# A change to a kernel

A Trainium2 kernel in raw Bass. Each change is traced through the code before it is run; then its result is given, and at the end why.

## The inputs

From the reference program:

~~~python
kernel_name = 'mk_seq_preln_d1_jaxref_r4_7b0c52'
~~~

The reference program's inputs, by name, type and shape:

~~~text
L0_attn_x: float32 [2, 2048, 256]
L0_attn_Wq: float32 [256, 256]
L0_attn_Wk: float32 [256, 256]
L0_attn_Wv: float32 [256, 256]
L0_attn_Wb: float32 [256, 4]
L0_attn_conv_q: float32 [256, 1, 4]
L0_attn_conv_k: float32 [256, 1, 4]
L0_attn_conv_v: float32 [256, 1, 4]
L0_attn_g: float32 [64]
L0_attn_Wo: float32 [256, 256]
L0_ffn_centroids: float32 [8, 256]
L0_ffn_routing_bias: float32 [8]
L0_ffn_Wfc_r: float32 [8, 1024, 256]
L0_ffn_Wproj_r: float32 [8, 256, 1024]
L0_ffn_Wfc_sh: float32 [2, 1024, 256]
L0_ffn_Wproj_sh: float32 [2, 256, 1024]
~~~

## The kernel

This version passes the check below. Parts that the changes do not touch are left out, as marked.

~~~python
from contextlib import ExitStack
import numpy as np
import concourse.bass as bass
from concourse import mybir
ALU = mybir.AluOpType
ACT = mybir.ActivationFunctionType
F32 = mybir.dt.float32
F16 = mybir.dt.float16
I32 = mybir.dt.int32
AX_X = mybir.AxisListType.X
P = 128
BATCH, SEQ, D = 2, 2048, 256
TOK = BATCH * SEQ
NH, HD = 4, 64
CH = 64
TAPS = 4
EPS = 1e-5
DB = D // P
GRP = 512
GT = GRP // P
GROUPS = TOK // GRP
ROUNDS = GROUPS // BATCH
GCH = GRP // CH
LEVELS = 6
FF = 1024
FB = FF // P
N_SH, N_RT, TOPK = 2, 8, 2
SLOTS = N_SH + N_RT
PIECE = 1024
PIECES = 2 * DB * FF // PIECE
SH_PIECES = N_SH * PIECES
RT_PIECES = N_RT * PIECES
# ... lines 33 to 36 left out
PROJ_ORDER = (2, 3, 6, 7, 4, 5, 0, 1)
CONV_ORDER = (2, 3, 4, 5, 0, 1)
XT = 256
SLOTS_A = 16
XB = XT // P
X_TILES = TOK // XT
TTOK = TOK // P
FULL_TILES = TOK * TOPK // XT
PAIR_TILES = N_RT * P // XT
R_TILES = FULL_TILES + PAIR_TILES
IDX_COLS = R_TILES * XB
X_SCALE = 256.0
W_SCALE = 256.0
# ... lines 50 to 52 left out
FED = 7
# ... lines 54 to 57 left out
G_EARLY, G_ROUTED = FED, FED + EARLY
G_FINAL = G_ROUTED + R_TILES
U_EARLY, U_ROUTED = N_SH * FED, N_SH * (FED + EARLY)
# ... lines 61 to 78 stand in the diff
class Ring:
    def __init__(self, banks, fills, sem_full, sem_empty):
        self.banks, self.fills = banks, fills
        self.at = {name: i for i, (name, _) in enumerate(fills)}
        self.sem_full, self.sem_empty = sem_full, sem_empty
        self.count = {e: sum(o == e for _, o in fills) for e in sem_empty}
        self.rank = [sum(o == e for _, o in fills[:i]) for i, (_, e) in enumerate(fills)]
    def bank(self, name):
        return self.banks[self.at[name] % len(self.banks)]
    def full(self, n, name):
        return self.sem_full, n * len(self.fills) + self.at[name] + 1
    def empty(self, n, name):
        i = self.at[name]
        e = self.fills[i][1]
        return self.sem_empty[e], n * self.count[e] + self.rank[i] + 1
    def free(self, n, name):
        i = self.at[name]
        if i >= len(self.banks):
            return self.empty(n, self.fills[i - len(self.banks)][0])
        last = [k for k in range(len(self.fills)) if k % len(self.banks) == i % len(self.banks)][-1]
# ... lines 99 to 108 stand in the diff
BACK_FILLS = (
    [("Y1", "act"), ("Z1", "dve")]
    + [(f"{w}{s - (w == 'XT')}", "dve" if w == "Z" else "act") for s in range(2, LEVELS) for w in ("Y", "XT", "Z")]
)
TAIL_FILLS = (
# ... lines 114 to 120 left out
AHEAD_FILLS = [(f"xnT{d}", "dve") for d in range(DB)]
DOWN_SLOTS = {1: (0, 0), 3: (0, 1), 5: (1, 0), 6: (1, 1)}
UP_SLOT = SLOTS_A - 4 * N_SH
class Tile:
    def __init__(self, g, rows=None, k=None, half=None):
        self.g, self.rows, self.k, self.half = g, rows, k, half
# ... lines 127 to 136 left out
    def turn(self):
# ... lines 138 to 156 left out
def early_tile(v):
    return Tile(G_EARLY + v, REST_ROWS[v])
# ... lines 159 to 165 left out
def late_units(eng, turn, up, down, between=None, spare=None, looped=L_TILES):
    units = [(early_tile(v), e) for v in range(EARLY) for e in range(N_SH)]
    units += [(routed_tile(i), 0) for i in range(L_TILES)]
    base = N_SH * EARLY
    def step(k):
        if k + 1 < len(units):
            up(*units[k + 1])
        if k + 2 < len(units) and units[k + 2][1] == 0:
            turn(units[k + 2][0])
        down(*units[k])
        if spare and k + 1 < len(LOADS):
            spare(k + 1)
        if between:
            between(k)
    turn(units[0][0])
    up(*units[0])
    if spare:
        spare(0)
    for k in range(base + PEELED):
        step(k)
    pairs = (looped - 2 - PEELED) // 2
    with eng.Fori(PEELED // 2, PEELED // 2 + pairs) as k:
        for j in range(2):
            up(looped_tile(k, j + 1), 0)
            turn(looped_tile(k, j + 2))
            down(looped_tile(k, j), 0)
    for k in range(base + PEELED + 2 * pairs, len(units)):
        step(k)
# ... lines 194 to 197 left out
for _v in range(FINAL):
    COMBOS += [("acc", PER_FINAL * _v + q) for q in range(PER_FINAL)]
    COMBOS += [("own", _v, c) for c in range(XB)]
# ... lines 201 to 211 stand in the diff
                extra(slot, t)
SPLIT_AT = [(8, 1), (9, 1), (13, 1), (14, 1), (8, 2), (9, 2), (13, 2), (14, 2)]
def build(nc, x, w_proj, conv_w, g_col, w_o, cent, bias, w_ffn,
          ident, lvl_masks, eye2, head_sel, head_ones, block_tri, row_iota, tile_iota, pref, lane_iota, col_iota, tok_base, part_iota, out):
    ctx = ExitStack()
    with ctx:
        def sb(name, shape, dt=F32):
# ... lines 219 to 224 left out
        ys_d = nc.dram_tensor("ys_d", (R_TILES * XT, D), F32).ap()
        W = sb("W", [P, SLOTS * PIECES, 2, PIECE], F16)
        arena = W[:, N_SH * PIECES:, :, :].rearrange("p a b c -> p (a b c)").bitcast(F32)
        late_room = sb("late_room", [P, 8192])
        arena_used = [0]
        def early(*shape):
            n = int(np.prod(shape))
            assert arena_used[0] + n <= N_RT * PIECES * PIECE, (arena_used, n)
            a = arena[:, arena_used[0]:arena_used[0] + n]
            arena_used[0] += n
            if len(shape) == 1:
                return a
            names = "abcd"[:len(shape)]
            return a.rearrange(f"p ({' '.join(names)}) -> p {' '.join(names)}",
                               **{k: s for k, s in zip(names[1:], shape[1:])})
        idt = sb("idt", [P, P])
        wstage = sb("wstage", [P, 2, PIECE])
        logits = sb("logits", [P, TTOK, N_RT])
        def carve(room, start, shape, dt=F32):
            n = int(np.prod(shape)) // (2 if dt == F16 else 1)
            a = room[:, start:start + n]
            a = a.bitcast(dt) if dt != F32 else a
            if len(shape) > 1:
                names = "abcd"[:len(shape)]
                a = a.rearrange(f"p ({' '.join(names)}) -> p {' '.join(names)}",
                                **{k: z for k, z in zip(names[1:], shape[1:])})
            return a, start + n
        late = 0
        xg, bt, yo, xs, hs = [], [], [], [], []
        for tiles, shape, dt in ((xg, (XB, D), F32), (bt, (XB, D), F32), (yo, (XB, D), F32),
                                 (xs, (2, DB, XT), F16), (hs, (2, FB, XT), F16)):
            for _ in range(2):
                tile, late = carve(late_room[:], late, shape, dt)
                tiles.append(tile)
# ... lines 259 to 279 stand in the diff
        eid = sb("eid", [P, XB * L_TILES], I32)
        pos_i = sb("pos_i", [P, 2, TTOK], I32)
        lane = sb("lane", [P, 2, TTOK], I32)
        col = sb("col", [P, 2, TTOK], I32)
# ... lines 284 to 286 left out
        at = 0
        acc, yrow = [], []
        for _ in range(ACCS):
            tile, at = carve(arena, at, (D,))
            acc.append(tile)
        for _ in range(YROWS):
            tile, at = carve(arena, at, (TOPK, D))
# ... lines 294 to 296 left out
        xnT = early(DB * GRP).bitcast(F16).rearrange("p (a d t) -> p a d t", a=2, d=DB)
        kr_room = early(GT * D)
        Kr = kr_room.rearrange("p (d t) -> p d t", d=DB)
        xn = kr_room.rearrange("p (k d) -> p k d", k=GT)
        KbT = early(DB, GRP)
        sqK = KbT
# ... lines 303 to 311 stand in the diff
            rooms.append(early(*shape))
        wo = early(DB, D)
        cen = early(DB, N_RT)
# ... lines 315 to 322 left out
        xl, _ = carve(late_room[:], 0, (GT, D))
# ... lines 324 to 348 left out
        rstd2 = early(GT)
        nmr2 = early(GT)
# ... lines 351 to 356 stand in the diff
        wo_scaled = sem("wo_scaled")
        xl_in = [sem(f"xl_in{b}") for b in range(BATCH)]
# ... lines 359 to 362 left out
        xn_ready = sem("xn_ready")
# ... lines 364 to 367 left out
        xnT_high = sem("xnT_high")
# ... lines 369 to 380 left out
        rnorm = sem("rnorm")
# ... lines 382 to 407 left out
        route_in = sem("route_in")
# ... lines 409 to 421 left out
        rw_high = sem("rw_high")
        rw_low = sem("rw_low")
        scored = sem("scored")
        route = sem("route")
        mask_ready = sem("mask_ready")
        ranked = sem("ranked")
        picked = sem("picked")
        tops_ready = sem("tops_ready")
        routed = sem("routed")
        lanes_hot = sem("lanes_hot")
        cols_hot = sem("cols_hot")
        cols_tagged = sem("cols_tagged")
        table_done = sem("table_done")
        idx_ready = sem("idx_ready")
# ... lines 436 to 443 left out
        fr = Ring([ps[:, b, :] for b in (0, 1)], FRONT_FILLS, sem("front_full"),
                  {"act": sem("front_act"), "dve": sem("front_dve")})
        bk = Ring([ps[:, b, :] for b in (2, 3)], BACK_FILLS, sem("back_full"),
                  {"act": sem("back_act"), "dve": sem("back_dve")})
        tl = Ring([ps[:, b, :] for b in (4, 7)], TAIL_FILLS, sem("tail_full"),
                  {"act": sem("tail_act"), "dve": sem("tail_dve")})
        ah = Ring([ps[:, 7, :]], AHEAD_FILLS, sem("ahead_full"), {"dve": sem("ahead_dve")})
# ... lines 451 to 482 left out
        def _(sp):
# ... lines 484 to 513 left out
            def load_tile(t):
                if t.turn >= 2:
                    sp.wait_ge(x_turned, t.turn - 1)
                sp.dma_start(xg[t.par], rows_of(x2n_d, t.rows)).then_inc(x_loaded[t.par], 16)
# ... lines 518 to 520 left out
            def load_piece(p):
                if p >= 2:
                    sp.wait_ge(rw_low, p - 1)
                else:
                    sp.wait_ge(w_split, SH_PIECES)
                src = w_ffn[SH_PIECES + p:SH_PIECES + p + 1].rearrange("a p n -> p (a n)")
                sp.dma_start(wstage[:, p % 2, :], src).then_inc(rw_in[p % 2], 16)
            PIECES_AT = {(6, 0): range(0, 4), (6, 1): range(4, 7), (6, 2): range(7, 8), (6, 3): range(8, 9),
                         (7, 0): range(9, 12), (7, 1): range(12, 15), (7, 2): range(15, 16)}
            for n in range(GROUPS):
                b = n % BATCH
# ... lines 532 to 537 stand in the diff
                    load_piece(p)
                if 0 <= n - 2 < FED:
# ... lines 540 to 542 left out
                sp.wait_ge(x2n_ready, GT * (n + 1))
                sp.dma_start(tokens(x2n_d, n), x2n).then_inc(tokens_out[b], 16)
# ... lines 545 to 548 left out
                sp.wait_ge(base_ready, n + 1)
                sp.dma_start(tokens(base_d, n), xr).then_inc(tokens_out[b], 16)
                for p in PIECES_AT.get((n, 3), ()):
# ... lines 552 to 566 stand in the diff
            load_base(early_tile(1))
            def load_before(k):
                for p in range(EP + 2 + sum(LOADS[:k + 1]), min(EP + 2 + sum(LOADS[:k + 2]), RT_PIECES)):
# ... lines 570 to 580 left out
            def store_routed(t):
                sp.wait_ge(y_out, t.unit() + 1)
                dst = ys_d[bass.ds(t.i * XT, XT), :].rearrange("(k p) d -> p k d", p=P)
# ... lines 584 to 622 left out
        def _(pool):
# ... lines 624 to 664 left out
            def ahead(slot, n, b):
# ... lines 666 to 673 left out
            def gather_static(i):
                t = routed_tile(i)
                pool.wait_ge(x_turned, t.turn - 1)
                for c in range(XB):
                    gather(t, c, idx[:, XB * i + c:XB * i + c + 1])
            def gather_looped(k, j):
                t = looped_tile(k, j)
                pool.wait_ge(x_turned, t.turn - 1)
                pool.tensor_copy(gath[:, j, :], idx[:, bass.ds(t.i * XB, XB)]).then_inc(gath_copied, 1)
                settled(pool, gath_copied, t.i - (PEELED - 1))
# ... lines 684 to 693 stand in the diff
                gather_static(i)
            pairs = (R_TILES - 2 - PEELED) // 2
# ... lines 696 to 700 left out
            def load_final(q):
                t = routed_tile(R_TILES + q)
                pool.wait_ge(x_turned, t.turn - 1)
# ... lines 704 to 724 left out
        def _(act):
# ... lines 726 to 732 left out
            def front(slot, n, b):
                def silu(m):
                    i = CONV_ORDER.index(m)
                    act.wait_ge(conv_step, 3 * DB * (TAPS - 1) * n + (TAPS - 1) * (i + 1))
                    at = conv_at(m, b)
                    act.activation(at, at, ACT.Silu).then_inc(silu_done, 1)
                    if m in (2, 3):
                        act.wait_ge(silu_done, 3 * DB * n + i + 1)
                        act.activation(sqK[:, m - DB], at, ACT.Square).then_inc(squares, 1)
                def project(m):
                    act.wait_ge(*fr.full(n, f"proj{m}"))
                    act.activation(pre[:, m, TAPS - 1:], fr.bank(f"proj{m}"), ACT.Copy,
                                   scale=1.0 / (X_SCALE * W_SCALE)).then_inc(pre_ready, 1)
                    act.activation(conv_at(m, b), fr.bank(f"proj{m}"), ACT.Copy,
                                   scale=cw_down[:, m:m + 1]).then_inc(fr.empty(n, f"proj{m}")[0], 1)
                def gate(d):
                    act.wait_ge(*fr.full(n, f"proj{3 * DB + d}"))
                    act.activation(th[b][:, d], fr.bank(f"proj{3 * DB + d}"), ACT.Tanh,
                                   scale=0.5 / (X_SCALE * W_SCALE)).then_inc(fr.empty(n, f"proj{3 * DB + d}")[0], 1)
# ... lines 752 to 757 left out
                if slot == 1:
                    if n >= 2:
                        act.wait_ge(*tl.empty(n - 2, f"ZK{DB - 1}"))
                    gate(0)
                if slot == 2:
# ... lines 763 to 776 stand in the diff
                    project(0)
                    silu(4)
                if slot == 6:
                    project(1)
# ... lines 781 to 803 left out
            def back(slot, n, b):
# ... lines 805 to 809 left out
            def tail(slot, n, b):
# ... lines 811 to 822 left out
                if slot == 11:
# ... lines 824 to 827 left out
                    for k in range(GT):
                        act.activation(x2n[:, k], xr[:, k], ACT.Identity, bias=nmr2[:, k:k + 1],
                                       scale=rstd2[:, k:k + 1]).then_inc(x2n_ready, 1)
                if slot == 13:
                    for d in range(DB):
                        put(tl, n, f"x2nT{d}", x2nT[:, d])
                if slot == 14 and n < FED:
                    act.wait_ge(*tl.empty(n, f"x2nT{DB - 1}"))
                    if n >= 2:
# ... lines 837 to 843 stand in the diff
                        act.wait_ge(*ah.full(n - 1, "xnT1"))
# ... lines 845 to 854 stand in the diff
                               scale=1.0 / (X_SCALE * W_SCALE)).then_inc(gelu_done, 1)
            def high(n, b, c):
                act.wait_ge(gelu_done, 4 * n + c + 1)
                act.activation(hs[b][:, 0, 2 * c:2 * c + 2].rearrange("p f t -> p (f t)"), up_bank(n, c),
                               ACT.Copy, scale=H_SCALE).then_inc(h_high, 1)
            def up_piece(slot, n, b):
# ... lines 861 to 867 left out
            def split_piece(slot, t):
                for p in range(SH_PIECES):
                    if (slot, t) == SPLIT_AT[p]:
                        act.wait_ge(w_in[p % 2], 16 * (p // 2 + 1))
                        act.activation(piece(p, 0), wstage[:, p % 2:p % 2 + 1, :], ACT.Copy, scale=W_SCALE).then_inc(w_high, 1)
            def split_high(p):
                act.wait_ge(rw_in[p % 2], 16 * (p // 2 + 1))
                if p == 0:
                    act.wait_ge(*fr.full(GROUPS - 1, "X"))
                    act.wait_ge(edges_kept, 2 * GROUPS)
                if p == EP // 2:
                    act.wait_ge(*bk.full(GROUPS - 1, f"Z{LEVELS - 1}"))
                    act.wait_ge(tt_ready, GROUPS)
                    act.wait_ge(masked, (LEVELS - 1) * GROUPS)
# ... lines 882 to 895 stand in the diff
                    act.wait_ge(route, 1)
                    act.activation(scr["bl"], scr["z"], ACT.Sigmoid).then_inc(scored, 1)
            run_attention(front, back, tail, ahead, up=up_piece, extra=extras)
            def x_high_half(t):
                act.wait_ge(x_turned, t.turn + 1)
                act.wait_ge(up_done, 4 * (t.unit() - (1 if t.routed else N_SH)))
                act.activation(xs[t.par][:, 0].rearrange("p d t -> p (d t)"), turn_bank, ACT.Copy,
                               scale=X_SCALE).then_inc(x_high, 1)
# ... lines 904 to 923 left out
        def _(pe):
# ... lines 925 to 935 left out
            def turn_back(ring, n, name, src, d):
                by_tile(ring, n, name, lambda to, k: pe.transpose(to, src[:, k, d * P:(d + 1) * P], idt[:]))
            def turn_out(ring, n, name, src, h):
                to = fill(ring, n, name)
                for k in range(2):
                    for d in range(DB):
                        last = pe.transpose(to[:, k * D + d * P:k * D + (d + 1) * P],
                                            src[:, d, (2 * h + k) * P:(2 * h + k + 1) * P], idt[:])
                last.then_inc(ring.sem_full, 1)
            def head_sums(dst, src):
                for k in range(GT):
                    for d in range(DB):
                        at = k * NH + d * (P // HD)
# ... lines 949 to 951 left out
            def front(slot, n, b):
                def project(m):
                    to = fill(fr, n, f"proj{m}")
                    parts = [(d, hw, hx) for d in range(DB) for hw, hx in ((0, 0), (0, 1), (1, 0))]
                    for q, (d, hw, hx) in enumerate(parts):
                        last = pe.matmul(to, wp[:, hw, d, m * P:(m + 1) * P], xnT[:, hx, d],
                                         start=(q == 0), stop=(q == len(parts) - 1))
                    last.then_inc(fr.sem_full, 1)
                if slot == 0:
                    if not n:
                        pe.wait_ge(wp_low, DB + 1)
                    for d in range(DB):
                        pe.wait_ge(*ah.empty(n, f"xnT{d}"))
                    project(2)
                    project(3)
# ... lines 967 to 981 stand in the diff
                        turn_back(fr, n, f"KT{d}", Kt[b], d)
# ... lines 983 to 1001 left out
            def back(slot, n, b):
# ... lines 1003 to 1018 left out
            def tail(slot, n, b):
# ... lines 1020 to 1057 left out
                if slot == 14:
                    for d in range(DB):
                        pe.wait_ge(*tl.empty(n, f"x2nT{d}"))
# ... lines 1061 to 1065 left out
                    last.then_inc(tl.sem_full, 1)
            def ahead(slot, n, b):
                if slot == 10:
# ... lines 1069 to 1076 stand in the diff
                    parts = [(d, hw, hx) for d in range(DB) for hw, hx in ((0, 0), (0, 1), (1, 0))]
                    for q, (d, hw, hx) in enumerate(parts):
# ... lines 1079 to 1097 left out
            def up_piece(slot, n, b):
# ... lines 1099 to 1110 left out
            def down_piece(slot, n, b):
# ... lines 1112 to 1118 left out
            def rank_rows():
                pe.wait_ge(kept, 1)
                pe.wait_ge(mask_ready, 1)
                maskf = scr["mask"].rearrange("p t e -> p (t e)")
# ... lines 1123 to 1138 stand in the diff
                if not isinstance(t.g, int) or t.turn:
                    pe.wait_ge(x_low, t.turn)
                for d in range(DB):
                    for c in range(XB):
                        last = pe.transpose(turn_bank[:, d * XT + c * P:d * XT + (c + 1) * P],
                                            xg[t.par][:, c, d * P:(d + 1) * P], idt[:])
                last.then_inc(x_turned, 1)
            def slot_of(t, e):
# ... lines 1147 to 1152 stand in the diff
                n = t.unit(e)
                if t.routed and isinstance(t.g, int) and t.i == 0:
# ... lines 1155 to 1160 stand in the diff
                    if paired(t):
                        up_pair(n, c, slots, xs[t.par])
                    else:
# ... lines 1164 to 1179 stand in the diff
            dve.wait_ge(const_in, CONSTS_IN)
            for d in range(DB):
                dve.tensor_scalar(wo[:, d], wo[:, d], gcol[:, d:d + 1], None, ALU.mult).then_inc(wo_scaled, 1)
            dve.tensor_scalar(cw_down, cw[:, :, TAPS - 1], 1.0 / (X_SCALE * W_SCALE), None, ALU.mult).then_inc(wp_low, 1)
            for a in range(DB):
                dve.wait_ge(wp_high, a + 1)
                dve.scalar_tensor_tensor(wp[:, 1, a], wp_stage[:, a], W_SCALE, wp[:, 0, a],
                                         ALU.mult, ALU.subtract).then_inc(wp_low, 1)
# ... lines 1188 to 1197 left out
            def by_head(a):
                return a.unsqueeze(2).to_broadcast([P, a.shape[-1], HD])
            def heads(a):
                return a.rearrange("p k (h e) -> p (k h) e", h=NH)
            def bank_heads(a):
                return a.rearrange("p (g e) -> p g e", e=HD)
            def front(slot, n, b):
                def convolve(m):
                    i = CONV_ORDER.index(m)
                    at = 3 * DB * (TAPS - 1) * n + (TAPS - 1) * i
                    dve.wait_ge(*fr.empty(n, f"proj{m}"))
                    if i == 0:
                        dve.wait_ge(hist_saved, n + 1)
                    for t in range(TAPS - 1):
                        if t:
# ... lines 1213 to 1231 stand in the diff
                if slot == 8:
                    dve.wait_ge(*fr.empty(n, f"proj{PROJ - 1}"))
# ... lines 1234 to 1252 left out
            def back(slot, n, b):
# ... lines 1254 to 1261 left out
            def tail(slot, n, b):
# ... lines 1263 to 1334 left out
                if slot == 8:
                    dve.wait_ge(xr_in[b], 16 * (it + 1))
                    for h in range(2):
                        name = f"attn{h}"
                        dve.wait_ge(*tl.full(n, name))
                        part = xr[:, 2 * h:2 * h + 2].rearrange("p k d -> p (k d)")
# ... lines 1341 to 1347 left out
                if slot == 14:
                    dve.wait_ge(*tl.full(n, "logits"))
                    at = b * (TTOK // BATCH) + GT * it
                    dve.tensor_copy(logits[:, at:at + GT, :],
                                    tl.bank("logits")[:, 0:GT * N_RT].rearrange("p (k e) -> p k e", e=N_RT)).then_inc(tl.empty(n, "logits")[0], 1)
                    if n < FED:
                        dve.wait_ge(fed_high, n + 1)
                        dve.scalar_tensor_tensor(xs[n % 2][:, 1], x2nT[:, :, 0:XT], X_SCALE, xs[n % 2][:, 0],
                                                 ALU.mult, ALU.subtract).then_inc(fed_low, 1)
            def ahead(slot, n, b):
                if slot == 3:
                    dve.wait_ge(xl_in[b], 16 * (n // BATCH + 1))
                    layer_stats(n, xl, bn, mv, rstd, stats)
# ... lines 1361 to 1371 stand in the diff
                dve.scalar_tensor_tensor(lo, up_bank(n, c), H_SCALE, hi, ALU.mult, ALU.subtract).then_inc(h_low, 1)
            def y_shared(t, e):
# ... lines 1374 to 1384 left out
            def up_piece(slot, n, b):
# ... lines 1386 to 1388 left out
            def down_piece(slot, n, b):
# ... lines 1390 to 1399 left out
            def then(ins, s=route):
                step[0] += 1
                ins.then_inc(route, 1)
                dve.wait_ge(route, step[0])
# ... lines 1404 to 1411 left out
                then(dve.tensor_reduce(r["mx"], r["tmp"], AX_X, ALU.max))
# ... lines 1413 to 1415 left out
            def router(part):
# ... lines 1417 to 1427 left out
                if part == 1:
# ... lines 1429 to 1433 left out
                    then(dve.tensor_tensor(r["cmp"], whole, steps, ALU.is_gt))
                    then(dve.tensor_reduce(r["nb"], r["cmp"], AX_X, ALU.add))
                    then(dve.tensor_scalar(r["used"], r["nb"], float(XT), None, ALU.mult))
                    then(dve.tensor_tensor(r["half"], r["inc"][:, TTOK - 1, :], r["used"], ALU.is_gt))
                    full, halves = r["ends"][:, 0:N_RT], r["ends"][:, N_RT:2 * N_RT]
                    then(dve.tensor_tensor_scan(r["tb"], r["onec"][:, 0:N_RT], r["nb"], 0.0, ALU.mult, ALU.add))
                    then(dve.tensor_tensor_scan(halves, r["onec"][:, 0:N_RT], r["half"], 0.0, ALU.mult, ALU.add))
                    then(dve.tensor_scalar(full, r["tb"], float(XB), None, ALU.mult))
                    then(dve.tensor_scalar(r["first"], r["tb"][:, N_RT - 1:N_RT], float(FULL_TILES), float(XB), ALU.max, ALU.mult))
                    then(dve.tensor_scalar(halves, halves, r["first"], None, ALU.add))
# ... lines 1444 to 1454 left out
                if part == 2:
                    for c, hot in enumerate(("oh1", "oh2")):
                        then(dve.tensor_tensor(r["tmp"], r[hot], r["pos"], ALU.mult))
                        then(dve.tensor_reduce(r["p12"][:, c], r["tmp"], AX_X, ALU.add))
                    then(dve.tensor_scalar(pos_i[:], r["p12"], -1.0, float(IDX_COLS * P - 1), ALU.mult, ALU.add))
                    then(dve.tensor_scalar(lane[:], pos_i[:], P - 1, None, ALU.bitwise_and))
                    then(dve.tensor_copy(r["lanef"], lane[:]))
# ... lines 1462 to 1477 stand in the diff
                if part == 5:
                    units = r["tc"].unsqueeze(2).to_broadcast([P, IDX_COLS, 2 * N_RT])
                    ends = r["ends"].unsqueeze(1).to_broadcast([P, IDX_COLS, 2 * N_RT])
                    then(dve.tensor_tensor(r["cmpt"], ends, units, ALU.is_le))
                    then(dve.tensor_reduce(r["es"], r["cmpt"], AX_X, ALU.add))
                    then(dve.tensor_tensor(r["behind"], r["first"].to_broadcast([P, IDX_COLS]), r["tc"], ALU.is_le))
                    then(dve.scalar_tensor_tensor(r["es"], r["behind"], -float(N_RT), r["es"], ALU.mult, ALU.add))
                    then(dve.tensor_scalar(r["es"], r["es"], float(N_RT - 1), None, ALU.min))
                    dve.tensor_scalar(eid[:, 0:IDX_COLS], r["es"], float(PIECES), float(SH_PIECES), ALU.mult, ALU.add).then_inc(routed, 1)
                    for e in range(N_SH):
                        own = eid[:, IDX_COLS:XB * L_TILES].rearrange("p (v e c) -> p v e c", e=N_SH, c=XB)[:, :, e]
# ... lines 1489 to 1495 stand in the diff
                        then(dve.tensor_tensor(r["tmp"], r[hot], r["sc"], ALU.mult))
                        then(dve.tensor_reduce(r["s12"][:, c], r["tmp"], AX_X, ALU.add))
                    dve.tensor_tensor(score_diff[:], r["s12"][:, 0], r["s12"][:, 1], ALU.subtract).then_inc(picked, 1)
            def split_low(p):
                dve.wait_ge(rw_high, p + 1)
                dve.scalar_tensor_tensor(piece(SH_PIECES + p, 1), wstage[:, p % 2:p % 2 + 1, :], W_SCALE,
                                         piece(SH_PIECES + p, 0), ALU.mult, ALU.subtract).then_inc(rw_low, 1)
            def extras(slot, t):
# ... lines 1504 to 1511 stand in the diff
                hi, lo = (xs[t.par][:, q].rearrange("p d t -> p (d t)") for q in range(2))
                dve.scalar_tensor_tensor(lo, turn_bank, X_SCALE, hi, ALU.mult, ALU.subtract).then_inc(x_low, 1)
            def unit_of(t, e):
                n, b = t.unit(e), t.unit_par(e)
# ... lines 1516 to 1521 stand in the diff
                combo, slot = COMBOS[k], k % YROWS
                dve.wait_ge(y_in[slot], 16 * TOPK * (k // YROWS + 1))
# ... lines 1524 to 1529 left out
                for c in range(TOPK):
                    if c:
                        dve.wait_ge(combined, TOPK * k + c)
# ... lines 1533 to 1564 left out
    heads = (i[:, None] // HD == i[None, :] // HD).astype(np.float32)
# ... lines 1566 to 1571 left out
    before = np.stack([(i[:, None] < i[None, :]), np.ones((P, P))], axis=1).astype(np.float32)
# ... lines 1573 to 1576 left out
        "row_iota": row(XT * np.arange(X_TILES) + P), "tile_iota": row(IDX_COLS - 1 - np.arange(IDX_COLS)),
# ... lines 1578 to 1585 left out
    up = np.concatenate([i["L0_ffn_Wfc_sh"], i["L0_ffn_Wfc_r"]]).transpose(0, 2, 1)
    down = np.concatenate([i["L0_ffn_Wproj_sh"], i["L0_ffn_Wproj_r"]]).transpose(0, 2, 1)
    up = up.reshape(SLOTS, DB, P, PIECE)
    down = down.reshape(SLOTS, FB, P, D).transpose(0, 2, 1, 3).reshape(SLOTS, P, PIECES // 2, PIECE).transpose(0, 2, 1, 3)
# ... lines 1590 to 1613 left out
~~~

## The check

Each version is built for the chip and then run in the instruction-level simulator with its race detector on. The run must end, and the outputs must be finite and agree with the reference within bounds. A version can fail by a data race, a semaphore race, a deadlock, NaN or inf, wrong values, a read of memory that it has not written, or a refusal by the build. The simulator fills memory that was never written with NaN and refuses most reads of bytes that still belong to an earlier tile.

## Change 1, to the kernel above

~~~diff
--- before.py
+++ after.py
@@ -61,18 +61,18 @@
 U_FINAL = U_ROUTED + R_TILES
 PEELED = 8
 L_TILES = R_TILES + N_SH * FINAL
-TABLE_STEP = 3
+TABLE_STEPS = (2, 4)
 LANE_TILES = 8
-LANES_HOT = TOPK * TTOK // LANE_TILES
+LANES_HOT = TTOK // LANE_TILES
 EP = 16
-ROUTER_AT = [(0, GROUPS + 3), (7, GROUPS + 3)]
-RANK_AT = (6, GROUPS + 3)
-ROUTER_STEPS = {0: (2,), 1: (3,), 2: (4, 5), 3: (6,)}
+ROUTER_AT = (0, GROUPS + 3)
+ROUTER_STEPS = {0: (2,), 1: (3,), 2: (5,), 3: (4,), 4: (6,)}
+CONST_ROOM = RT_PIECES * PIECE - 2 * GRP
 EARLY_AT = {(slot, t): (SLOTS_A // 2) * (t - GROUPS - 1) + slot // 2
             for t in (GROUPS + 1, GROUPS + 2) for slot in range(1, SLOTS_A, 2)}
-LOADS = [1, 1, 1, 0, 0, 3, 3, 3, 3, 1]
-TABLE_ROOM = (RT_PIECES - 13) * PIECE
-TABLE_PIECE = RT_PIECES - 13
+LOADS = [1, 1, 1, 2, 1, 2, 2, 2, 2, 2]
+TABLE_PIECE = RT_PIECES - 8
+TABLE_ROOM = TABLE_PIECE * PIECE
 assert EP + sum(LOADS) == RT_PIECES and len(LOADS) == N_SH * EARLY
 def pieces_of(k):
     return range(EP + sum(LOADS[:k]), EP + sum(LOADS[:k + 1]))
@@ -99,10 +99,10 @@
         e = self.fills[last][1]
         return self.sem_empty[e], n * self.count[e] - (self.count[e] - self.rank[last] - 1)
 FRONT_FILLS = (
-    [(f"proj{m}", "act") for m in PROJ_ORDER[:5]]
-    + [("ssq", "act")]
-    + [(f"proj{m}", "act") for m in PROJ_ORDER[5:]]
+    [(f"proj{m}", "act") for m in PROJ_ORDER[:6]]
+    + [("ssq", "act"), (f"proj{PROJ_ORDER[6]}", "act")]
     + [(f"tokK{h}", "dve") for h in range(2)]
+    + [(f"proj{PROJ_ORDER[7]}", "act")]
     + [(f"KT{d}", "act") for d in range(DB)]
     + [("AT", "dve"), ("edges", "act"), ("X", "act")]
 )
@@ -201,11 +201,12 @@
 assert len(COMBOS) == TTOK
 def token_tile(combo):
     return ACC_TILES[combo[1]] if combo[0] == "acc" else XB * REST_ROWS[EARLY + combo[1]] + combo[2]
-def run_attention(front, back, tail, ahead, down=None, up=None, extra=None):
+def run_attention(front, back, tail, ahead, down=None, up=None, extra=None, lead=False):
     for t in range(GROUPS + 4):
         for slot in range(SLOTS_A):
-            for stage, n, last in ((back, t - 2, GROUPS), (tail, t - 3, GROUPS), (front, t - 1, GROUPS), (ahead, t, GROUPS),
-                                   (down, t - 5, FED), (up, t - 4, FED)):
+            own = ((back, t - 2, GROUPS), (tail, t - 3, GROUPS), (front, t - 1, GROUPS), (ahead, t, GROUPS))
+            fed = ((down, t - 5, FED), (up, t - 4, FED))
+            for stage, n, last in (fed + own if lead else own + fed):
                 if stage and 0 <= n < last:
                     stage(slot, n, n % BATCH)
             if extra:
@@ -259,21 +260,26 @@
         assert late <= 8192
         at = TABLE_ROOM
         scr = {}
-        for name, shape, dt in (("laneh", (TOPK * TTOK, P), F16), ("colh", (2, TOPK * TTOK, IDX_COLS), F16),
-                                ("lanec", (P,), F32), ("colc", (IDX_COLS,), F32), ("tilec", (TTOK,), F32),
-                                ("partc", (1,), F32), ("lanef", (TOPK, TTOK), F32), ("colf", (TOPK, TTOK), F32),
-                                ("partrow", (IDX_COLS,), F32)):
-            scr[name], at = carve(arena, at, shape, dt)
+        for name, shape in (("lanef", (TOPK, TTOK)), ("colf", (TOPK, TTOK)), ("partrow", (IDX_COLS,)),
+                            ("s12", (2, TTOK)), ("p12", (2, TTOK))):
+            scr[name], at = carve(arena, at, shape)
         picks = [(name, (TTOK, N_RT)) for name in ("z", "bl", "mask", "inc", "pos", "over")]
         scr["cmpt"], _ = carve(arena, at, (IDX_COLS, 2 * N_RT))
         assert IDX_COLS * 2 * N_RT <= len(picks) * TTOK * N_RT
-        for name, shape in (*picks, ("rc", (2, P)), ("prefc", (N_RT,)), ("biasc", (N_RT,)), ("kc", (X_TILES,)),
-                            ("tc", (IDX_COLS,)), ("onec", (TTOK,)), ("sc", (TTOK, N_RT)),
+        for name, shape in (*picks, ("onec", (TTOK,)),
                             ("oh1", (TTOK, N_RT)), ("oh2", (TTOK, N_RT)), ("tmp", (TTOK, N_RT)),
-                            ("m", (TTOK,)), ("mx", (TTOK,)), ("s12", (2, TTOK)),
-                            ("p12", (2, TTOK)), ("cmp", (N_RT, X_TILES)), ("nb", (N_RT,)), ("tb", (N_RT,)),
+                            ("m", (TTOK,)), ("mx", (TTOK,)), ("nb", (N_RT,)), ("tb", (N_RT,)),
                             ("used", (N_RT,)), ("half", (N_RT,)), ("start", (N_RT,)), ("shift", (N_RT,)),
-                            ("ends", (2 * N_RT,)), ("first", (1,)), ("es", (IDX_COLS,)), ("behind", (IDX_COLS,))):
+                            ("ends", (2 * N_RT,)), ("first", (1,))):
+            scr[name], at = carve(arena, at, shape)
+        scr["cmp"], _ = carve(arena, at, (N_RT, X_TILES))
+        for name, shape in (("laneh", (TTOK, P)), ("colh", (2, TTOK, IDX_COLS))):
+            scr[name], at = carve(arena, at, shape, F16)
+        assert at <= CONST_ROOM
+        at = CONST_ROOM
+        for name, shape in (("rc", (2, P)), ("prefc", (N_RT,)), ("biasc", (N_RT,)), ("kc", (X_TILES,)), ("tc", (IDX_COLS,)),
+                            ("lanec", (P,)), ("colc", (IDX_COLS,)), ("tilec", (TTOK,)), ("partc", (1,)),
+                            ("sc", (TTOK, N_RT)), ("es", (IDX_COLS,)), ("behind", (IDX_COLS,))):
             scr[name], at = carve(arena, at, shape)
         assert at <= N_RT * PIECES * PIECE
         score_diff = sb("score_diff", [P, TTOK])
@@ -303,9 +309,9 @@
         hist = [early(3 * DB, TAPS - 1) for _ in range(BATCH)]
         masks = early(LEVELS, P)
         CT = early(LEVELS - 1, GT, P)
-        Y = early(GT, P)
+        Y, room = carve(arena, CONST_ROOM, (GT, P))
         AT = Y
-        XTr = early(GT, P)
+        XTr, room = carve(arena, room, (GT, P))
         X, QT, VT, KT, Kt, th = ([early(*shape)] for shape in ((GT, P), (DB, GRP), (DB, GRP), (DB, GRP), (GT, D), (DB, GRP)))
         assert arena_used[0] > EP * PIECE
         for rooms, shape in ((X, (GT, P)), (QT, (DB, GRP)), (VT, (DB, GRP)), (KT, (DB, GRP)), (Kt, (GT, D)), (th, (DB, GRP))):
@@ -351,6 +357,7 @@
         ssq = early(GT * NH)
         esq = early(DB * GCH * BATCH)
         oss = early(GT * NH)
+        assert arena_used[0] <= CONST_ROOM
         ps = ctx.enter_context(nc.psum_tensor("ps", [P, 8, 512], F32))
         const_in = sem("const_in")
         consts_made = sem("consts_made")
@@ -532,6 +539,15 @@
                 if n:
                     sp.wait_ge(tokens_out[1 - b], 32 * ((n + 1) // 2))
                 sp.dma_start(xr, tokens(x, n)).then_inc(xr_in[b], 16)
+                if n == GROUPS - 1:
+                    sp.wait_ge(xn_ready, GT * GROUPS)
+                    load_tile(early_tile(0))
+                    load_tile(early_tile(1))
+                    sp.wait_ge(*bk.full(GROUPS - 1, f"Z{LEVELS - 1}"))
+                    for dst, src in ((scr["rc"], block_tri), (scr["prefc"], pref), (scr["biasc"], bias),
+                                     (scr["kc"], row_iota), (scr["tc"], tile_iota), (scr["lanec"], lane_iota),
+                                     (scr["colc"], col_iota), (scr["tilec"], tok_base), (scr["partc"], part_iota)):
+                        sp.dma_start(dst, src).then_inc(route_in, 16)
                 if 0 <= n - 1 < FED:
                     load_base(fed_tile(n - 1))
                 for p in PIECES_AT.get((n, 0), ()):
@@ -552,15 +568,7 @@
                     load_piece(p)
             for b in range(BATCH):
                 sp.wait_ge(tokens_out[b], 32 * ROUNDS)
-            sp.wait_ge(xn_ready, GT * GROUPS)
-            load_tile(early_tile(0))
-            load_tile(early_tile(1))
             load_base(early_tile(0))
-            sp.wait_ge(*tl.empty(GROUPS - 1, "logits"))
-            for dst, src in ((scr["rc"], block_tri), (scr["prefc"], pref), (scr["biasc"], bias),
-                             (scr["kc"], row_iota), (scr["tc"], tile_iota), (scr["lanec"], lane_iota),
-                             (scr["colc"], col_iota), (scr["tilec"], tok_base), (scr["partc"], part_iota)):
-                sp.dma_start(dst, src).then_inc(route_in, 16)
             for p in range(EP, EP + 2):
                 load_piece(p)
             store_acc(fed_tile(FED - 1))
@@ -684,10 +692,9 @@
                 for c in range(XB):
                     gather(t, c, gath[:, j, c:c + 1])
             for c in range(TOPK):
-                half = scr["colh"][:, 0, TTOK * c:TTOK * (c + 1)]
-                if not c:
-                    pool.wait_ge(cols_tagged, 1)
-                pool.tensor_tensor(half, half, scr["tilec"].unsqueeze(2).to_broadcast([P, TTOK, IDX_COLS]),
+                hot = scr["colh"][:, 0]
+                pool.wait_ge(cols_tagged, c + 1)
+                pool.tensor_tensor(hot, hot, scr["tilec"].unsqueeze(2).to_broadcast([P, TTOK, IDX_COLS]),
                                    ALU.mult).then_inc(cols_hot, 1)
             pool.wait_ge(idx_ready, 1)
             for i in range(PEELED):
@@ -763,14 +770,14 @@
                     gate(1)
                     silu(2)
                 if slot == 3:
-                    silu(3)
                     if n >= 2:
                         act.wait_ge(v_products, n - 1)
                     project(4)
                 if slot == 4:
+                    silu(3)
+                    project(5)
                     act.wait_ge(*fr.full(n, "ssq"))
                     act.copy(ssq, fr.bank("ssq")[:, 0:GT * NH]).then_inc(fr.empty(n, "ssq")[0], 1)
-                    project(5)
                 if slot == 5:
                     if n >= 2:
                         act.wait_ge(o_ready, n - 1)
@@ -837,7 +844,7 @@
                         act.wait_ge(up_done, 4 * N_SH * (n - 1))
                     act.activation(xs[n % 2][:, 0], x2nT[:, :, 0:XT], ACT.Copy, scale=X_SCALE).then_inc(fed_high, 1)
             def ahead(slot, n, b):
-                if slot == 9:
+                if slot == 8:
                     act.wait_ge(nmr_ready, n + 1)
                     if n:
                         act.wait_ge(*fr.full(n - 1, "tokK1"))
@@ -845,10 +852,10 @@
                     for k in range(GT):
                         act.activation(xn[:, k], xl[:, k], ACT.Identity, bias=nmr[:, k:k + 1],
                                        scale=rstd[:, k:k + 1]).then_inc(xn_ready, 1)
-                if slot == 10:
-                    for d in range(DB):
-                        act.wait_ge(*ah.full(n, f"xnT{d}"))
-                        act.activation(xnT[:, 0, d], ah.bank(f"xnT{d}"), ACT.Copy, scale=X_SCALE).then_inc(xnT_high, 1)
+                if slot in (10, 11):
+                    d = slot - 10
+                    act.wait_ge(*ah.full(n, f"xnT{d}"))
+                    act.activation(xnT[:, 0, d], ah.bank(f"xnT{d}"), ACT.Copy, scale=X_SCALE).then_inc(xnT_high, 1)
             def gelu(n, c):
                 act.wait_ge(up_done, 4 * n + c + 1)
                 act.activation(up_bank(n, c), up_bank(n, c), ACT.Gelu,
@@ -882,14 +889,14 @@
                     act.wait_ge(v_products, GROUPS - 1)
                     act.wait_ge(o_ready, GROUPS - 1)
                 if p == TABLE_PIECE:
-                    act.wait_ge(table_done, 1)
+                    act.wait_ge(table_done, TOPK)
                 act.activation(piece(SH_PIECES + p, 0), wstage[:, p % 2:p % 2 + 1, :], ACT.Copy,
                                scale=W_SCALE).then_inc(rw_high, 1)
             def extras(slot, t):
                 split_piece(slot, t)
                 if (slot, t) in EARLY_AT:
                     split_high(EARLY_AT[slot, t])
-                if (slot, t) == ROUTER_AT[0]:
+                if (slot, t) == ROUTER_AT:
                     act.wait_ge(kept, 1)
                     act.wait_ge(route_in, 16 * ROUTE_IN)
                     act.activation(scr["sc"], logits[:], ACT.Sigmoid).then_inc(scored, 1)
@@ -967,15 +974,15 @@
                 if 1 <= slot <= 3:
                     project((6, 7, 4)[slot - 1])
                 if slot == 4:
+                    project(5)
                     pe.wait_ge(squares, DB * (n + 1))
                     head_sums(fill(fr, n, "ssq"), sqK).then_inc(fr.sem_full, 1)
-                    project(5)
                 if slot == 5:
                     project(0)
+                    turn_out(fr, n, "tokK0", Kr, 0)
                 if slot == 6:
+                    turn_out(fr, n, "tokK1", Kr, 1)
                     project(1)
-                    for h in range(2):
-                        turn_out(fr, n, f"tokK{h}", Kr, h)
                 if slot == 7:
                     pe.wait_ge(*fr.empty(n, "tokK1"))
                     for d in range(DB):
@@ -1069,8 +1076,8 @@
                     pe.wait_ge(xn_ready, GT * (n + 1))
                     if n >= 3:
                         pe.wait_ge(*tl.empty(n - 3, "attn1"))
-                    for d in range(DB):
-                        turn_back(ah, n, f"xnT{d}", xn, d)
+                if slot in (10, 11):
+                    turn_back(ah, n, f"xnT{slot - 10}", xn, slot - 10)
             def up_part(n, c, slot, x_halves):
                 for f in range(2):
                     cols = slice((2 * c + f) * P, (2 * c + f + 1) * P)
@@ -1123,16 +1130,13 @@
                 pe.matmul(rank_bank[:, 0:TTOK * N_RT], scr["rc"][:, 0], maskf, start=True, stop=True)
                 pe.matmul(rank_bank[:, TTOK * N_RT:2 * TTOK * N_RT], scr["rc"][:, 1], maskf,
                           start=True, stop=True).then_inc(ranked, 1)
-            def rank_at(slot, t):
-                if (slot, t) == RANK_AT:
-                    rank_rows()
-            run_attention(front, back, tail, ahead, down=down_piece, up=up_piece, extra=rank_at)
-            def table():
-                pe.wait_ge(lanes_hot, LANES_HOT)
-                pe.wait_ge(cols_hot, TOPK)
-                for q in range(TOPK * TTOK):
+            run_attention(front, back, tail, ahead, down=down_piece, up=up_piece, lead=True)
+            def table(c):
+                pe.wait_ge(lanes_hot, LANES_HOT * (c + 1))
+                pe.wait_ge(cols_hot, c + 1)
+                for q in range(TTOK):
                     last = pe.matmul(rank_bank[:, 0:2 * IDX_COLS].rearrange("p (a n) -> p a n", a=2), scr["laneh"][:, q], scr["colh"][:, :, q],
-                                     start=(q == 0), stop=(q == TOPK * TTOK - 1))
+                                     start=(c == 0 and q == 0), stop=(c == TOPK - 1 and q == TTOK - 1))
                 last.then_inc(table_done, 1)
             def turn(t):
                 pe.wait_ge(*x_there(t))
@@ -1147,6 +1151,7 @@
                 if t.routed:
                     return pe.value_load(eid[0:1, bass.ds(XB * t.i + e, 1)], min_val=0, max_val=(SLOTS - 1) * PIECES)
                 return e
+            pair_slots = {}
             def paired(t):
                 return t.routed and isinstance(t.g, int) and t.i < PAIR_TILES
             def up(t, e):
@@ -1155,6 +1160,8 @@
                     pe.wait_ge(routed, 1 + N_SH)
                     pe.wait_ge(rw_low, RT_PIECES)
                 slots = [slot_of(t, c) for c in range(XB)] if paired(t) else [slot_of(t, e)]
+                if paired(t):
+                    pair_slots[t.i] = slots
                 pe.wait_ge(x_low, t.turn + 1)
                 for c in range(4):
                     pe.wait_ge(h_low, 4 * n + (c - 3))
@@ -1164,16 +1171,19 @@
                         up_part(n, c, slots[0], xs[t.par])
             def down(t, e):
                 n, b = t.unit(e), t.unit_par(e)
-                slots = [slot_of(t, c) for c in range(XB)] if paired(t) else [slot_of(t, e)] * XB
+                slots = pair_slots[t.i] if paired(t) else [slot_of(t, e)] * XB
                 pe.wait_ge(h_low, 4 * n + 4)
                 pe.wait_ge(y_out, n - 1)
                 for c in range(XB):
                     last = down_part(b, c, slots[c])
                 last.then_inc(down_done, 1)
+            def spare(k):
+                if k == 0:
+                    rank_rows()
             def between(k):
-                if k == TABLE_STEP:
-                    table()
-            late_units(pe, turn, up, down, between)
+                if k in TABLE_STEPS:
+                    table(TABLE_STEPS.index(k))
+            late_units(pe, turn, up, down, between, spare)
         @block.vector
         def _(dve):
             dve.wait_ge(consts_made, CONSTS_MADE)
@@ -1213,19 +1223,20 @@
                             dve.wait_ge(conv_step, at + t)
                         dve.scalar_tensor_tensor(conv_at(m, b), pre[:, m, t:t + GRP], cw[:, m, t:t + 1],
                                                  conv_at(m, b), ALU.mult, ALU.add).then_inc(conv_step, 1)
-                if slot in (1, 2):
-                    convolve(CONV_ORDER[slot - 1])
+                if slot in (1, 3):
+                    convolve(CONV_ORDER[slot // 2])
                 if slot == 4:
                     convolve(4)
                 if slot == 5:
                     convolve(5)
+                if slot in (5, 6):
+                    h = slot - 5
+                    name = f"tokK{h}"
+                    dve.wait_ge(rnorm, n + 1)
+                    dve.wait_ge(*fr.full(n, name))
+                    dve.tensor_tensor(heads(Kt[b][:, 2 * h:2 * h + 2]), bank_heads(fr.bank(name)),
+                                      by_head(ssq[:, 2 * NH * h:2 * NH * (h + 1)]), ALU.mult).then_inc(fr.empty(n, name)[0], 1)
                 if slot == 6:
-                    dve.wait_ge(rnorm, n + 1)
-                    for h in range(2):
-                        name = f"tokK{h}"
-                        dve.wait_ge(*fr.full(n, name))
-                        dve.tensor_tensor(heads(Kt[b][:, 2 * h:2 * h + 2]), bank_heads(fr.bank(name)),
-                                          by_head(ssq[:, 2 * NH * h:2 * NH * (h + 1)]), ALU.mult).then_inc(fr.empty(n, name)[0], 1)
                     convolve(0)
                 if slot == 7:
                     convolve(1)
@@ -1361,11 +1372,11 @@
                 if slot == 6:
                     dve.wait_ge(rstd_ready, n + 1)
                     dve.scalar_tensor_tensor(nmr, mv[:, :, 0], -1.0, rstd, ALU.mult, ALU.mult).then_inc(nmr_ready, 1)
-                if slot == 10:
-                    for d in range(DB):
-                        dve.wait_ge(xnT_high, DB * n + d + 1)
-                        dve.scalar_tensor_tensor(xnT[:, 1, d], ah.bank(f"xnT{d}"), X_SCALE, xnT[:, 0, d],
-                                                 ALU.mult, ALU.subtract).then_inc(ah.empty(n, f"xnT{d}")[0], 1)
+                if slot in (10, 11):
+                    d = slot - 10
+                    dve.wait_ge(xnT_high, DB * n + d + 1)
+                    dve.scalar_tensor_tensor(xnT[:, 1, d], ah.bank(f"xnT{d}"), X_SCALE, xnT[:, 0, d],
+                                             ALU.mult, ALU.subtract).then_inc(ah.empty(n, f"xnT{d}")[0], 1)
             def low(n, b, c):
                 dve.wait_ge(h_high, 4 * n + c + 1)
                 hi, lo = (hs[b][:, q, 2 * c:2 * c + 2].rearrange("p f t -> p (f t)") for q in range(2))
@@ -1462,16 +1473,16 @@
                     then(dve.tensor_scalar(col[:], pos_i[:], 7, None, ALU.logical_shift_right))
                     then(dve.tensor_copy(r["colf"], col[:]))
                 hot, tagged = r["colh"][:, 0], r["colh"][:, 1]
-                if part == 3:
-                    own = r["colf"].rearrange("p c t -> p (c t)").unsqueeze(2).to_broadcast([P, TOPK * TTOK, IDX_COLS])
-                    then(dve.tensor_tensor(hot, r["colc"].unsqueeze(1).to_broadcast([P, TOPK * TTOK, IDX_COLS]), own,
-                                           ALU.is_equal))
+                if part in (3, 4):
+                    c = part - 3
+                    if c:
+                        dve.wait_ge(table_done, 1)
+                    own = r["colf"][:, c].unsqueeze(2).to_broadcast([P, TTOK, IDX_COLS])
+                    then(dve.tensor_tensor(hot, r["colc"].unsqueeze(1).to_broadcast([P, TTOK, IDX_COLS]), own, ALU.is_equal))
                     dve.tensor_scalar(tagged, hot, r["partc"], None, ALU.mult).then_inc(cols_tagged, 1)
-                if part in (2, 4):
-                    c = part // 2 - 1
                     for q in range(TTOK // LANE_TILES):
                         tiles = slice(LANE_TILES * q, LANE_TILES * (q + 1))
-                        dve.tensor_tensor(r["laneh"][:, TTOK * c + LANE_TILES * q:TTOK * c + LANE_TILES * (q + 1)],
+                        dve.tensor_tensor(r["laneh"][:, tiles],
                                           r["lanec"].unsqueeze(1).to_broadcast([P, LANE_TILES, P]),
                                           r["lanef"][:, c, tiles].unsqueeze(2).to_broadcast([P, LANE_TILES, P]),
                                           ALU.is_equal).then_inc(lanes_hot, 1)
@@ -1489,7 +1500,7 @@
                         dve.tensor_scalar(own, r["tc"][:, 0:XB * FINAL].rearrange("p (v c) -> p v c", c=XB), 0.0, float(e * PIECES),
                                           ALU.mult, ALU.add).then_inc(routed, 1)
                 if part == 6:
-                    dve.wait_ge(table_done, 1)
+                    dve.wait_ge(table_done, TOPK)
                     then(dve.tensor_copy(r["partrow"], rank_bank[:, IDX_COLS:2 * IDX_COLS]))
                     dve.tensor_tensor(idx[:], rank_bank[:, 0:IDX_COLS], r["partrow"], ALU.add).then_inc(idx_ready, 1)
                     for c, hot in enumerate(("oh1", "oh2")):
@@ -1504,8 +1515,8 @@
                 split_piece(slot, t)
                 if (slot, t) in EARLY_AT:
                     split_low(EARLY_AT[slot, t])
-                if (slot, t) in ROUTER_AT:
-                    router(ROUTER_AT.index((slot, t)))
+                if (slot, t) == ROUTER_AT:
+                    router(0)
             run_attention(front, back, tail, ahead, down=down_piece, up=up_piece, extra=extras)
             def x_low_half(t):
                 dve.wait_ge(x_high, t.turn + 1)
@@ -1516,6 +1527,8 @@
                 for c in range(4):
                     low(n, b, c)
             def split(k):
+                if k == 0:
+                    router(1)
                 for p in pieces_of(k):
                     split_low(p)
             def combine(k):
~~~

### Trace

1. Hunks in order.
- Constants: TABLE_STEPS (2, 4), LANES_HOT = 4, ROUTER_STEPS, CONST_ROOM = 31744, LOADS, TABLE_PIECE = 24.
- FRONT_FILLS: proj5 before ssq, tokK0 and tokK1 before proj1.
- run_attention: `lead` runs fed stages first (PE only).
- scr: new carve, half-size laneh and colh, cmp over laneh, constants at CONST_ROOM.
- Y, XTr: moved to CONST_ROOM; one new assert.
- SP: early tile loads and nine route DMAs move to n == 7.
- Pool: two passes over colh.
- ACT, PE, DVE front and ahead: reordered slots; xnT split over slots 10 and 11.
- PE: table in two calls, rank_rows in spare(0), pair_slots cached.
- DVE: router parts 3 and 4 loop c; router(1) moves to split(0).

2. Front ring order. The fills are 0 proj2, 1 proj3, 2 proj6, 3 proj7, 4 proj4, 5 proj5, 6 ssq, 7 proj0, 8 tokK0, 9 tokK1, 10 proj1, 11 KT0, 12 KT1, 13 AT, 14 edges, 15 X. PE issues 2,3 | 6 | 7 | 4 | 5, ssq | 0, tokK0 | tokK1, 1 | KT: the same order. ACT drains 5 then ssq in slot 4, 0 in slot 5, 1 in slot 6. DVE drains tokK0 in slot 5 and tokK1 in slot 6. Ranks agree.

3. Can slot 4 deadlock? PE waits `squares, DB * (n + 1)` after project(5). Squares of m = 3 come from ACT `silu(3)`, ahead of ACT's project(5), and need DVE `convolve(CONV_ORDER[slot // 2])` at slot 3, index 1, m = 3. That needs proj3 drained, slot 0 work. ssq uses bank 0 after proj4, drained in ACT slot 3. tokK0 uses bank 0 after ssq; tokK1 bank 1 after proj0; proj1 bank 0 after tokK0, drained in DVE slot 5, which waits rnorm. The rnorm producer is left out; its input ssq is copied in ACT slot 4. No cycle shows.

4. Kr and xn share kr_room. ACT writes xn at slot 8 after `fr.full(n - 1, "tokK1")`, so PE has read Kr. PE's Kr reads follow `squares`, which follow silu_done. Ordered.

5. ah ring, one bank (7), shared with tl. xnT1 at slot 11 needs xnT0 emptied, DVE slot 10. Before xnT0 PE waits `tl.empty(n - 3, "attn1")`. Does a later tail fill in bank 7 overtake DVE's read of xnT1? PE's tail waits at slots 11 to 13 are left out, so this stays open but unproven.

6. Carve sums in words. From 24576: 328 for the first five; picks 6*256 = 1536; onec 32; oh1, oh2, tmp 768; m, mx 64; nb, tb 16; four of 8 = 32; ends 16; first 1. That is 2793. laneh 32*128/2 = 2048 and colh 2*32*72/2 = 2304 give 7145, against 7168 to CONST_ROOM. Constants: 256+8+8+16+72+128+72+32+1+256+72+72 = 993, within 1024. Asserts hold. cmpt takes 1152 of 1536.

7. Overlays. cmpt (part 5, step 2) covers z, bl, mask, inc and part of pos; pos was last read in part 2 (step 0), and mask by rank_rows before `ranked`. Part 4 now follows part 5 but, apart from the hot it has just written itself, reads only colf, lanef, colc, lanec, partc. Part 6 reads oh1, oh2, sc. cmp is a part 1 value; laneh is first written in part 3, on the same engine behind `then` waits. Closed.

8. Y and XTr against the constants. SP waits `bk.full(GROUPS - 1, "Z5")`. PE's Z5 is the last back fill, and matmuls complete in program order, as the Trainium skill states in its TensorE page, so PE's Y and XTr reads are over. The printed ring puts Y5 and XT4 before Z5. AT = Y is consumed before Y1 replaces it. sc, es and behind are written after route_in or later. Ordered.

9. Shift of the early arrays by 1024. The assert `arena_used[0] > EP * PIECE` follows the first set of 5632 words, so X[0] starts above 10752, beyond the 8192 guarded at `p == EP // 2`. The second set stays above piece 15. Closed.

10. SP at n = 7. load_tile of early tiles 0 and 1 writes xg over xl: xn_ready = 32 closes that. The x2n_d rows: n = 7 waits tokens_out[0] >= 128 (groups 0, 2, 4, 6), and n = 6 waited tokens_out[1] >= 96 (1, 3, 5). Only group 7 rows would be unsafe; REST_ROWS is left out, but the unfed halves of seven groups exist to serve the first two entries. Blocking: Z5 of group 7 falls in t = 9 and needs pieces only up to 7; pieces 0 to 8 are issued in n = 6. Piece 9 is needed at t = 10 slot 3. No cycle.

11. Removed ordering. The old route DMAs followed `tokens_out[b], 32 * ROUNDS` and `tl.empty(GROUPS - 1, "logits")`. Now route_in can complete before group 7's x2n and xr leave. Does router(0), at (0, 11), write z or mask over xr or x2n while SP's DMA reads them? DVE has waited tl.full(7, "logits"), so PE's and ACT's reads are done; the DMA reads are not covered by that. ACT's `act.wait_ge(kept, 1)` still precedes `scored`. What raises kept, and where xr and x2n lie in the arena, are left out. This remains the open risk.

12. Two-pass table. c = 0 at DVE step 1 (part 3): hot, tagged, four laneh writes; cols_tagged 1, lanes_hot 4. Pool multiplies hot after cols_tagged 1, so DVE's tagged has read it; cols_hot 1. rank_rows fills all 512 columns of rank_bank. Part 6 waits table_done 2.

13. Late deadlock check. PE step 4 runs up(5), turn(6), down(4), table(1). DVE step 4 does its up(5) and down(4) before part 6 waits, and part 4 was at step 3. ACT piece 24: starts are 16, 17, 18, 19, 21, 22, 24, so k = 6, spare inside step 5, after table(1). rank_rows in PE spare(0) meets DVE router(1) in split(0), both after up(units[0]); mask_ready comes from router(0) earlier. No cycle.

14. pair_slots: up(k) stores before down(k), for tiles i < 4. In `lead`, fed work only precedes own work on PE; down slots 1, 3, 5, 6 consume the previous t's up slots 8 to 15. Fine on printed lines.

15. Weighing. Printed counts, ring order, carves and two-pass reuse all close. The riskiest new access is router(0)'s scr writes over arena bytes that group 7's output DMAs may still read; only `kept`, or the hidden placement, can close it. The z block starts at word 24904, and nothing printed puts xr or x2n there. The next risk is bank 7 at slot 11. Either would be a data race, but neither follows from printed lines, so the forecast is a pass with moderate confidence.

Verdict before the run: it passes the check (chance of passing: 60 in 100).

### Result

The version failed with a data race.

~~~text
RaceCondition: Single-core race (core 0)
WRITE(W) without proper synchronization with prior op READ(W) which is DVE instruction #832, but this WRITE is only synchronized with DVE instructions through #829.
Prior Instruction I-15583 : DVE TensorTensor wait:S[route]>=58 out=[dt.int32@idx_set:[[72, 128], [1, 72]]] in=[dt.float32@ps_set+3584:[[4096, 128], [1, 72]], dt.float32@W_set+32896:[[40960, 128], [1, 72]]] op=AluOpType.add  update:S[idx_ready]++1
Current Instruction I-2326 : ACT Activation wait:S[table_done]>=2 out=[dt.float16@W_set+65536:[[81920, 128], [1, 1024]]] in=[dt.float32@wstage_set:[[2048, 128], [1, 1024]], 0, 256, 0] func=ActivationFunctionType.Copy  update:S[rw_high]++1
~~~

## Trying a fix

ACT's `split_high(24)` writes W_set+65536 in fp16, arena words 24576 to 25087. DVE #832, the `idx` add in part 6, reads W_set+32896 in fp32; less the arena's base of 8192, that is word 24704, `partrow`. The new carve puts `partrow` and `s12` into piece 24. ACT waits only `table_done` 2, which starts part 6 rather than ending it. Piece 24's load waits `rw_low` 23, after `split_low(22)`, likely #829; `split_low(23)`, the copy and the add follow. ACT must wait for the add and for part 6's last use of `s12`, which raises `picked`. Pieces 26 onward load only after `split_low(24)`, behind part 6; piece 25's high half holds no part 6 operand. Moving the arrays fails for space: 23 words remain below `CONST_ROOM`.

~~~diff
--- before.py
+++ after.py
@@ -891,4 +891,6 @@
                 if p == TABLE_PIECE:
                     act.wait_ge(table_done, TOPK)
+                    act.wait_ge(idx_ready, 1)
+                    act.wait_ge(picked, 1)
                 act.activation(piece(SH_PIECES + p, 0), wstage[:, p % 2:p % 2 + 1, :], ACT.Copy,
                                scale=W_SCALE).then_inc(rw_high, 1)
~~~

`idx_ready` closes the `partrow` read and `picked` the `s12` accesses. Each is raised once, so a count of 1 suffices. Part 6 ends DVE step 4 and needs PE's `table(1)` of step 4; ACT waits in step 5, and DVE splits piece 24 only after part 6 anyway, so no cycle appears. Space is unchanged. Later overlays and left-out late code could hide a second race, but the printed overlays above piece 24 are ordered. A pass is likely. Chance of passing: 84 in 100.

The patched version passed the check.

The run confirms that ordering ACT's write behind part 6 clears the race; the patched version was not run on a chip. The patch cures the fault and gives up the overlap of piece 24's high split, and of the ACT work queued behind it, with part 6. `picked` comes later on DVE than `idx_ready`. "Moving the arrays fails for space" is false: reordering the carve needs no room. Placing ACT in step 5 guessed at left-out lines.

## Why change 1 failed

An overwrite is safe only if it is ordered after the last read and the last write of the bytes; `table_done` follows the readers of `laneh`, but not part 6's uses of `partrow` and `s12`. Before the change piece 19's high half held only `laneh`, while `partrow` and `s12` lay in low halves of pieces 27 and 30, whose loads wait `rw_low` behind part 6.

A chip could be harmed: the Trainium skill's architecture page calls unsynchronised concurrent access to the same memory a real hazard (not run).

The trace in hindsight. Step 13 reached the piece and asked only for a cycle: "ACT piece 24: starts are 16, 17, 18, 19, 21, 22, 24, so k = 6". It did not ask which names lie in the words that piece overwrites. Step 7 checked overlays only among scratch arrays, never against the incoming weights, so its "Closed." came too early. Its list "Part 6 reads oh1, oh2, sc" also leaves out `partrow` and `s12`. Step 15's claim that the carves close holds for their sums but not for their overlays, and the access it calls the riskiest is not the one that raced. The two-pass reuse of `laneh` and `colh` in step 12 does close.

The sums of step 6 recount correctly. The two risks left open in steps 5 and 11 stand on lines the patched version shares, and the checker reported neither there.

To carry over. When a change reorders scratch arrays in a room that later data overwrites, list which arrays now lie under each overwriting write and check that the write is ordered after their last read and last write, not just after the uses the old layout had there.
